# A change to a kernel

A Trainium2 kernel in raw Bass. Each change is traced through the code before it is run; then its result is given, and at the end why.

## The inputs

From the reference program:

~~~python
kernel_name = 'mk_early_fusion_embed_d2_tok_img768_r4_f64e65'
~~~

The reference program's inputs, by name, type and shape:

~~~text
x: float32 [8, 2, 128, 128]
x_txt: int32 [8, 128]
mask_BS_i2_0: int32 [8, 128]
L0_tok_proj_w: float32 [192, 512]
L0_tok_proj_b: float32 [192]
L0_tok_pos_emb: float32 [1, 64, 192]
L0_txt_token_table: float32 [8000, 192]
L0_txt_segm_table: float32 [3, 192]
L0_attn_W_biv: float32 [192, 192]
L0_attn_b_biv: float32 [192]
L0_attn_W_decay: float32 [1, 192]
L0_attn_b_decay: float32 [1]
L0_attn_W_in: float32 [192, 192]
L0_attn_b_in: float32 [192]
L0_ffn_router_w: float32 [192, 8]
L0_ffn_router_b: float32 [8]
L0_ffn_w1: float32 [8, 192, 288]
L0_ffn_b1: float32 [8, 288]
L0_ffn_w2: float32 [8, 288, 192]
L0_ffn_b2: float32 [8, 192]
L1_attn_qkv_w: float32 [576, 192]
L1_attn_proj_w: float32 [192, 192]
L1_attn_proj_b: float32 [192]
L1_ffn_ln_gamma: float32 [192]
L1_ffn_ln_beta: float32 [192]
L1_ffn_router_w: float32 [192, 8]
L1_ffn_w1: float32 [8, 192, 768]
L1_ffn_w2: float32 [8, 768, 192]
~~~

## The kernel

This version passes the check below. Parts that the changes do not touch are left out, as marked.

~~~python
from contextlib import ExitStack
import numpy as np
import concourse.bass as bass
from concourse import mybir
F32 = mybir.dt.float32
BF16 = mybir.dt.bfloat16
F16 = mybir.dt.float16
I32 = mybir.dt.int32
U32 = mybir.dt.uint32
ALU = mybir.AluOpType
ACT = mybir.ActivationFunctionType
AX = mybir.AxisListType.X
P = 128
B, NPATCH, NTXT, D = 8, 64, 128, 192
T = NPATCH + NTXT
NTOK = B * T
NJ = NTOK // P
NPJ = B * NPATCH // P
KC = 96
NK = D // KC
PD = 512
VOCAB, NSEG = 8000, 3
NB = D // 3
NCH = 4
NE = 8
TOPK = 2
NA = TOPK * NJ
NT = NTOK * TOPK // P + NE - 1
GR = 64
NT0 = -(-(NTOK * TOPK // GR + NE - 1) * GR // P)
NTS = (NT0, NT)
# ... lines 32 to 36 left out
NH, HD = 12, 16
ROWS = 1 + NTOK
NPAD = 8
OROWS = NTOK + NPAD * P
EPS = 1e-5
TCH = 64
NCHUNK = T // TCH
PBLK = (8,) * 7
PAIRS = sum(PBLK)
PAIR0 = T - 2 * PAIRS
RING = 4
NWARM = 12
YRING = 8
NV = 2
C1 = 3.140625
C2 = np.pi - C1
MAGIC = 1.5 * 2.0 ** 23
C_ID, C_IOTA, C_MASK = 0, P, 2 * P
KV = KC + KC // HD
C_THR = C_MASK + KV
C_RST = C_THR + NJ
C_TOK = C_RST + NE * NJ
C_PADQ = C_TOK + NA
C_EPS, C_HPI, C_PART, C_MAGIC = C_PADQ + 32, C_PADQ + 33, C_PADQ + 34, C_PADQ + 35
C_EPS2 = C_MAGIC + 2
C_TOK1 = C_EPS2 + 1
C_LAND = C_TOK1 + NA
C_PAD1 = C_LAND + 32
NCON0 = C_PAD1 + 32
C_TRI, C_ONE = NCON0, NCON0 + P
NCONST = NCON0 + 2 * P
LANDED = [16 * (sum(1 for n in range(NT0) if n % YRING == (i - 1) % YRING) + (i - 1) // YRING + 1) if i else 16
          for i in range(32)]
LAND = (min(LANDED[1:]) - 16, max(LANDED))
WQ = 3 * D + NE + 1
DL = D + NE
WKV = D + DL
def build(nc, x, out):
    ctx = ExitStack()
    with ctx:
        def sb(name, shape, dt=F32):
            return ctx.enter_context(nc.sbuf_tensor(name, shape, dt))
        def sem(name):
            return ctx.enter_context(nc.semaphore(name))
        class Chain:
            def __init__(self, eng, s):
                self.eng, self.sem, self.n = eng, s, 0
            def __call__(self, ins):
                self.n += 1
                ins.then_inc(self.sem, 1)
                self.eng.wait_ge(self.sem, self.n)
        DX = D + 64
        D2 = DX + TOPK
        xd = [nc.dram_tensor(f"xn_rows{l}", [ROWS, w], F32, kind="Internal").ap() for l, w in enumerate((D, D2))]
        ybuf = nc.dram_tensor("expert_rows", [TOPK * NTOK + 32 * P, D], F32, kind="Internal").ap()
# ... lines 92 to 154 left out
        def carve(reg, n):
            nonlocal o
            o += n
            return reg[:, o - n:o]
# ... lines 159 to 164 left out
        U = NCH * TCH
        def unit(v, n):
            return v.rearrange("p (c a t) -> p c a t", c=n, a=NCH)
        class Buffers:
            def __init__(self, front, back):
                at = 0
                def take(v, n):
                    nonlocal at
                    at += n * U
                    return unit(v[:, at - n * U:at], n)
                self.sq, self.th, self.rk = take(front, 3), take(front, 2), take(front, 1)
                self.trig, self.fq, self.rd, self.cs = take(front, 3), take(front, 2), take(front, 1), take(front, 1)
                at = 0
                self.v, self.vv, self.qk = take(back, 3), take(back, 3), take(back, 3)
                self.nn, self.yy = self.qk[:, 0:2], self.qk[:, 2:3]
        negI = carve(reg1, P)
        halfI = carve(reg1, P)
        LW = P + 2 * NE
        idw = carve(reg1, 3 * LW).rearrange("p (c w) -> p c w", c=3)
        basew = carve(reg1, NCH * 3 * 2 * NE).rearrange("p (t c w) -> p t c w", t=NCH, c=3)
        ODD = (0, 8, 24, 41)
        NODD = ODD[-1]
# ... lines 187 to 193 left out
        def of_pairs(v, first, n):
            return v[:, first * 48:(first + n) * 48].rearrange("p (i a r c) -> p i a r c", a=NCH, r=3, c=4)
# ... lines 196 to 198 left out
        PAIR_BANK = (0, 6, 7, 4, 5, 6, 7)
# ... lines 200 to 251 left out
        psum = ctx.enter_context(nc.psum_tensor("bank", [P, 8 * 512], F32))
        bank = [psum[:, 512 * i:512 * (i + 1)] for i in range(8)]
# ... lines 254 to 293 left out
        att_ones = sem("att_ones"); base1_ready = sem("base1_ready"); pr_read = sem("pr_read")
        kv_mm = sem("kv_mm"); k_ev = sem("k_ev"); v_ev = sem("v_ev"); q_mm = sem("q_mm"); q_ev = sem("q_ev")
        bb_ready = sem("bb_ready"); bias_mm = sem("bias_mm"); rwg_ready = sem("rwg_ready")
        st_mm = sem("st_mm"); st_ev = sem("st_ev"); nd_mm = sem("nd_mm"); att_ready = sem("att_ready")
# ... lines 298 to 301 left out
        NPAIR = NJ // 2
        NBP = B // 2
        SLOTS = 32
        NGRP = T // SLOTS
        ring = [bank[2 + b][:, :].rearrange("p (t a c) -> p t a c", a=NCH, c=4) for b in range(2)]
        def slot(i):
            g, s = divmod((i - 1) % (2 * SLOTS), SLOTS)
            return ring[g][:, s]
        LG_BANK = 6
        X_BANKS = (0, 2)
        XF_BANKS = (0, 2)
        H_BANKS = 2
        Y_BANKS = ((6, 7), (0, 1))
        TB = (0, 1, 4, 5)
        PR_BANK = [(4, 7), (4, 7), (4, 7), (0, 1)]
        NAACT, NAP = 10, (13, 12)
# ... lines 318 to 320 left out
        BIV_BANK, DEC_BANK, INJ_BANK = (6, 7, 0), 1, (4, 5, 6)
        RECIP_AT = 18
        XT_BASE = {1: 0, 2: NPAIR, 3: NPAIR + 2}
        def trio(i):
            return [i, NPJ + 2 * i, NPJ + 2 * i + 1]
        GROUPS = {1: [list(range(4 * g, 4 * g + 4)) for g in range(3)],
                  2: [list(range(NPJ)), list(range(NPJ, NJ))]}
        ACC = ((0, 2), (2, 4), (4, 8), (8, 12))
        GROUPS[3] = [list(range(*ab)) for ab in ACC]
        LN_BASE = {1: 0, 2: 3, 3: 5, 4: 5 + len(ACC)}
        GROUPS[4] = [trio(i) for i in range(NBP)]
        def ln_sem(n, g):
            return LN_BASE[n] + g + 1
        def ln_cols(n, g):
            if n == 3:
                return slice(*ACC[g])
            if n == 2:
                return slice(GROUPS[2][g][0], GROUPS[2][g][-1] + 1)
            m = len(GROUPS[n][0])
            return slice(m * g, m * g + m)
        def tok_rows(dram, first=0):
            return dram[first:first + NTOK, :].rearrange("(j p) n -> p j n", p=P)
        b3 = [P, 3, NCH, TCH]
        def chunk(v, c):
            return v[..., c * TCH:(c + 1) * TCH]
        def dec2(c, n):
            return chunk(dec, c).unsqueeze(1).to_broadcast([P, n, NCH, TCH])
        def entries(c, sl):
            return Mf[:, sl, :, c * TCH:(c + 1) * TCH]
        def theta2(ns, eng, link, c):
            S = sets[c]
            eng.wait_ge(sq_ready, c + 1)
            link(ns.tensor_tensor(S.th[:, 0], S.sq[:, 0], S.sq[:, 1], ALU.add))
            ns.tensor_tensor(S.th[:, 0], S.th[:, 0], S.sq[:, 2], ALU.add).then_inc(th2_ready, 1)
        def squares_of(act, c):
            nc.scalar.activation(sets[c].sq, chunk(biv, c) if c else biv0, ACT.Square).then_inc(sq_ready, 1)
        def theta_of(act, c):
            S = sets[c]
            act.wait_ge(th2_ready, c + 1)
            nc.scalar.activation(S.th[:, 1], S.th[:, 0], ACT.Sqrt, scale=0.25).then_inc(th_ready, 1)
        def root_of(act, c):
            act.wait_ge(twice_ready, 1)
            nc.scalar.activation(sets[c].rd[:, 0], chunk(dec, c), ACT.Sqrt).then_inc(rd_ready, 1)
        def turns_of(act, link, c):
            S = sets[c]
            act.wait_ge(th_ready, c + 1)
            link(nc.scalar.activation(S.yy[:, 0], S.th[:, 1], ACT.Identity, bias=con[:, C_MAGIC:C_MAGIC + 1],
                                      scale=float(1.0 / np.pi)))
            link(nc.scalar.activation(S.yy[:, 0], S.yy[:, 0], ACT.Identity, bias=con[:, C_MAGIC + 1:C_MAGIC + 2]))
            nc.scalar.activation(S.nn[:, 0], S.yy[:, 0], ACT.Copy, scale=-C1)
            nc.scalar.activation(S.nn[:, 1], S.yy[:, 0], ACT.Copy, scale=-C2).then_inc(turns_ready, 1)
        def trig_of(act, link, c):
            sine_of(act, c)
            cosine_of(act, link, c)
        def sine_of(act, c):
            S = sets[c]
            act.wait_ge(y_ready, c + 1)
            nc.scalar.activation(S.trig[:, 0], S.yy[:, 0], ACT.Sin).then_inc(sin_ready, 1)
        def cosine_of(act, link, c):
            S = sets[c]
            link(nc.scalar.activation(S.trig[:, 1], S.yy[:, 0], ACT.Abs))
            nc.scalar.activation(S.trig[:, 2], S.trig[:, 1], ACT.Sin, bias=con[:, C_HPI:C_HPI + 1],
                                 scale=-1.0).then_inc(trig_ready, 1)
        def recip_of(dve, V, link, c):
            S = sets[c]
            dve.wait_ge(th_ready, c + 1)
            link(V.tensor_scalar(S.rk[:, 0], S.th[:, 1], 2.0, 1e-8, ALU.mult, ALU.max))
            V.reciprocal(S.rk[:, 0], S.rk[:, 0]).then_inc(rk_ready, 1)
        def turns(l, i, ring):
            return l * sum(1 for n in range(NT0) if n % ring == i % ring) + i // ring
        def wait_scatters(eng, l):
            for s in range(YRING):
                eng.wait_ge(scat[s], 16 * sum(1 for n in NTS[0:l + 1] for i in range(n) if i % YRING == s))
        def load_acc(eng, p):
            wait_scatters(eng, 0)
            buf = (xn, a1)[p]
            rows = tok_rows(ybuf, p * NTOK)
            for g, ab in enumerate(ACC):
                js = slice(*ab)
                eng.dma_start(buf[:, js, :], rows[:, js, :]).then_inc(acc_ld[g], 16)
# ... lines 401 to 469 left out
        def _(pool):
# ... lines 471 to 479 left out
            G = nc.gpsimd
            def angle_left(c):
                S = sets[c]
                pool.wait_ge(turns_ready, c)
                link(G.tensor_tensor(S.nn[:, 0], S.nn[:, 0], S.th[:, 1], ALU.add))
                G.tensor_tensor(S.yy[:, 0], S.nn[:, 0], S.nn[:, 1], ALU.add).then_inc(y_ready, 1)
            def quaternion(c):
                S = sets[c]
# ... lines 488 to 542 left out
            def route_share(l):
                G = nc.gpsimd
                pool.wait_ge(slot_ready, l + 1)
                for a in range(NAACT, NAP[l]):
                    G.tensor_scalar(oneA[:, a, :], iotab[:, :], slf[:, 2, a:a + 1], None,
                                    ALU.is_equal).then_inc(oneP_ready, 1)
            def expert_dma(l):
                def gather(i):
                    if i >= RING:
                        pool.wait_ge(tx_ev if l else tx_mm, l * NT0 + i - RING + 1)
                    pool.indirect_dma_start(xs[:, i % RING, 0:(D, D2)[l]], None, xd[l],
                                            bass.IndirectOffsetOnAxis(ap=idxs[:, i:i + 1], axis=0)
                                            ).then_inc(xs_ready[i % RING], 16)
# ... lines 556 to 603 left out
        def _(act):
# ... lines 605 to 612 left out
            def ln_std(n, g):
                m = ln_sem(n, g)
                js = ln_cols(n, g)
                act.wait_ge(var_ready, m)
                if n == 4:
                    nc.scalar.activation(sd2[:, 1, js], mv[:, js, 1], ACT.Sqrt, bias=con[:, C_EPS2:C_EPS2 + 1],
                                         scale=1.0 + EPS)
                nc.scalar.activation(sd2[:, 0, js] if n == 4 else std[:, js], mv[:, js, 1], ACT.Sqrt,
                                     bias=con[:, C_EPS:C_EPS + 1]).then_inc(std_ready, 1)
            def ln_norm(n, g, src):
                act.wait_ge(rstd_ready, ln_sem(n, g))
                if n == 2 and g == 0:
                    for i in range(4):
                        last = nc.scalar.activation(nmr[:, i:i + 1], mv[:, i, 0:1], ACT.Identity, scale=rstd[:, i:i + 1])
                    link(last)
                    link(nc.scalar.activation(nmr[:, 0:4], nmr[:, 0:4], ACT.Copy, scale=-1.0))
                for j, i in zip(GROUPS[n][g], range(NJ)[ln_cols(n, g)]):
                    nc.scalar.activation(xn[:, j, :], src[:, j, :], ACT.Identity,
                                         bias=nmr[:, i:i + 1], scale=rstd[:, i:i + 1]).then_inc(xn_ready, 1)
            ln_std(1, 0)
            ln_norm(1, 0, h)
            def squares_q0(c):
                act.wait_ge(q0_ready, c)
                nc.scalar.activation(sets[c].cs[:, 0], sets[c].fq[:, 1], ACT.Square).then_inc(cs_ready, 1)
            def keep_decay(n, ps, t0, t1):
                act.wait_ge(proj_mm, n)
                nc.scalar.activation(dec[:, :, t0:t1], ps, ACT.Tanh, scale=0.5).then_inc(ev_act, 1)
            def keep_injection(n, cc, ps, t0, t1):
                act.wait_ge(proj_mm, n)
                nc.scalar.activation(Mt[:, t0:t1, :, cc, 3].rearrange("p t a -> p a t"), ps, ACT.Copy).then_inc(ev_act, 1)
            def text(bk):
                return bank[bk][:, :].rearrange("p (a t) -> p a t", a=NCH)
            def text_injection(cc):
                keep_injection(12 + cc, cc, text(INJ_BANK[cc]), NPATCH, T)
            def xt_evac(q):
                act.wait_ge(xt_psum, q + 1)
                col = 256 * (q % NPAIR)
                nc.scalar.activation(xT[0:KC, :, col:col + 256],
                                     bank[q % 2][0:KC, :].rearrange("p (k t) -> p k t", k=NK),
                                     ACT.Copy).then_inc(xT_ready, 1)
            def norm5(i):
                act.wait_ge(rstd_ready, ln_sem(4, i))
                for n, j in enumerate(trio(i)):
                    q = 3 * i + n
                    nc.scalar.activation(xn[:, j, :], h[:, j, :], ACT.Identity, bias=nm2[:, 1, q:q + 1],
                                         scale=rs2[:, 1, q:q + 1]).then_inc(xn5_ready, 1)
# ... lines 659 to 710 left out
            def squares_v(c):
                act.wait_ge(v_ready, c)
                nc.scalar.activation(sets[c].sq, sets[c].v, ACT.Square).then_inc(sqv_ready, 1)
            def keep_diagonal(c):
                act.wait_ge(asm_mm, 4 * (c - 1) + 1)
                nc.scalar.activation(entries(c, slice(0, 6, 5)),
                                     bank[4][:, :].rearrange("p (e a t) -> p e a t", e=2, a=NCH), ACT.Copy)
                nc.scalar.activation(entries(c, slice(10, 11)),
                                     bank[7][:, 0:U].rearrange("p (e a t) -> p e a t", e=1, a=NCH),
                                     ACT.Copy).then_inc(diag_ev, 1)
            def keep_pairs(b):
                act.wait_ge(pair_mm, b + 1)
                nc.scalar.activation(comp[b].rearrange("p i a r c -> p (i a r c)"), bank[PAIR_BANK[b]][:, 0:48 * PBLK[b]],
                                     ACT.Copy).then_inc(pair_ready, 1)
            def keep_off(c):
                for r, (bk, sl) in enumerate(((5, slice(1, 5, 3)), (6, slice(6, 10, 3)), (4, slice(2, 9, 6)))):
                    if (c, r) == (2, 2):
                        keep_pairs(0)
                    act.wait_ge(asm_mm, 4 * (c - 1) + 2 + r)
                    nc.scalar.activation(entries(c, sl), bank[bk][:, :].rearrange("p (e a t) -> p e a t", e=2, a=NCH),
                                         ACT.Copy).then_inc(off_ev, 1)
                act.wait_ge(diag_ev, c)
                act.wait_ge(off_ev, 3 * c)
                act.sem_inc(m_ready, 1)
# ... lines 735 to 771 left out
            def route_share(l):
                act.wait_ge(slot_ready, l + 1)
                for half in range(2):
                    a0, a1_ = half * NAACT // 2, (half + 1) * NAACT // 2
                    for a in range(a0, a1_):
                        last = nc.scalar.activation(oneA[:, a, :], iotab[:, :], ACT.Abs, bias=slf[:, 2, a:a + 1],
                                                    scale=-1.0)
                    link(last)
                    nc.scalar.activation(oneA[:, a0:a1_, :], oneA[:, a0:a1_, :], ACT.Relu,
                                         bias=con[:, C_ONE:C_ONE + 1], scale=-1.0).then_inc(oneS_ready, 1)
            def experts(l, func, hid):
                def nonlin(i, p):
                    act.wait_ge(g1_mm, l * NT0 + i + 1)
                    if hid == HID0:
                        nc.scalar.activation(hact2[:, p, 0:hid], bank[2 + p][:, 0:hid], func).then_inc(act_done, 1)
                    else:
                        half = hid // 2
                        nc.scalar.activation(hT2[:, p, 0:half], bank[2 + 2 * p][:, 0:half], func)
                        nc.scalar.activation(hT2[:, p, half:hid], bank[3 + 2 * p][:, 0:half],
                                             func).then_inc(act_done, 1)
                def copy_w1(i, p):
                    e = act.value_load(et[0:1, i:i + 1], min_val=0, max_val=NE - 1)
                    nc.scalar.activation(w1r[:, p, W1R // 2:W1R],
                                         w1b.rearrange("p e f -> p (e f)")[:, bass.ds(e * W1R + W1R // 2, W1R // 2)],
                                         ACT.Copy).then_inc(w1r_act, 1)
                    return e
                def copy_w2(i, p, e):
                    if i >= 2:
                        act.wait_ge(g2_mm, l * NT0 + i - 1)
                    nc.scalar.activation(w2r[:, p, :],
                                         w2b.rearrange("p e c n -> p (e c n)")[:, bass.ds(e * W2R, W2R)],
                                         ACT.Copy).then_inc(w2r_act, 1)
                def upper_w1(i):
                    e = act.value_load(et[0:1, 2 * i + 1:2 * i + 2], min_val=0, max_val=NE - 1)
                    if i >= 3:
                        act.wait_ge(g1_mm, i - 2)
                    nc.scalar.activation(w1u[:, i % 3, :],
                                         w1a.rearrange("p e k f -> p (e k f)")[:, bass.ds(e * W1U, W1U)],
                                         ACT.Copy).then_inc(w1r_act, 1)
                    return e
                def upper_w2(i, e):
                    if i >= 2:
                        act.wait_ge(g2_mm, i - 1)
                    nc.scalar.activation(w2u[:, i % 2, :],
                                         w2a.rearrange("p e c n -> p (e c n)")[:, bass.ds(e * W2U, W2U)],
                                         ACT.Copy).then_inc(w2r_act, 1)
# ... lines 818 to 859 left out
            def xt3_evac(q):
                act.wait_ge(xt_psum, XT_BASE[3] + q + 1)
                nc.scalar.activation(xT3[:, q, :], bank[q % 2][:, 0:3 * P], ACT.Copy).then_inc(xT_ready, 1)
            def v_evac(g):
                for r in range(2):
                    act.wait_ge(k_ev, 2 * g + r + 1)
                    ps, q = two_banks[1 + r], 2 * g + r
                    c = slice(6 * r, 6 * r + 4, 3) if g == 0 else slice(3 * q - 5, 3 * q - 3)
                    nc.scalar.activation(lgx[:, c, :], ps[:, :, 2 * D:WKV], ACT.Copy).then_inc(l3_ev, 1)
                    nc.scalar.activation(vb4[:, 2 * q:2 * q + 2, :, 0:KC],
                                         ps[:, :, D:2 * D].rearrange("p j (a n) -> p j a n", a=NK),
                                         ACT.Copy).then_inc(v_ev, 1)
            for q in range(2):
                ln_std(3, q)
# ... lines 874 to 882 left out
            def att_evac(i):
                act.wait_ge(at_mm, i + 1)
                t = NPJ + 2 * i
                nc.scalar.activation(attT[0:KC, :, t * P:(t + 2) * P],
                                     bank[5][0:KC, :].rearrange("p (g t) -> p g t", g=NK), ACT.Copy).then_inc(at_ev, 1)
                nc.scalar.activation(attT[0:KC, :, i * P:(i + 1) * P],
                                     bank[6][0:KC, 0:2 * P].rearrange("p (g t) -> p g t", g=NK),
                                     ACT.Copy).then_inc(at_ev, 1)
# ... lines 891 to 913 left out
        def _(dve):
            link = Chain(dve, dve_self)
            V = nc.vector
# ... lines 917 to 930 left out
            def ln_start(n, g, src, ahead=0):
                cols = list(zip(GROUPS[n][g], range(NJ)[ln_cols(n, g)]))
                for j, i in cols[ahead:]:
                    last = V.bn_stats(st[:, i, :], src[:, j, :])
                link(last)
                for j, i in cols:
                    last = V.bn_aggr(mv[:, i, :], st[:, i, :])
                last.then_inc(var_ready, 1)
# ... lines 939 to 953 left out
            def xt_evac_pair(n, q):
                dve.wait_ge(xt_psum, XT_BASE[n] + q + 1)
                V.tensor_copy(xT[0:KC, :, 256 * q:256 * q + 256],
                              bank[q % 2][0:KC, :].rearrange("p (k t) -> p k t", k=NK)).then_inc(xT_ready, 1)
# ... lines 958 to 968 left out
            def text_rows(q):
                V.tensor_tensor(h[:, NPJ + 2 * q:NPJ + 2 * q + 2, :],
                                bank[4 + q][:, 0:2 * D].rearrange("p (a n) -> p a n", a=2),
                                sinpos[:, :].unsqueeze(1).to_broadcast([P, 2, D]), ALU.add).then_inc(seg_ev, 1)
            def add_tokens(q):
                dve.wait_ge(gath[q], 32)
                dve.wait_ge(seg_ev, q + 1)
                js = slice(NPJ + 2 * q, NPJ + 2 * q + 2)
                link(V.tensor_tensor(h[:, js, :], h[:, js, :], xn[:, js, :], ALU.add))
# ... lines 978 to 989 left out
            def number_tokens(c):
                V.tensor_scalar(tokb[:, 0:NJ], con[:, c:c + NJ], partb[:, 0:1], None, ALU.add)
                V.tensor_scalar(tokb[:, NJ:NA], con[:, c:c + NJ], partb[:, 0:1], -1.0, ALU.add, ALU.mult)
# ... lines 993 to 1001 left out
            S = setA
# ... lines 1003 to 1038 left out
            def product(t, entries, s, half):
                ch = slice(2 * half, 2 * half + 2)
                if s:
                    dve.wait_ge(scan_self[half], 2 * s)
                turn = entries[:, ch, :, 0:3]
                V.tensor_tensor(turn, turn, slot(t)[:, ch, 0:3].unsqueeze(2).to_broadcast([P, 2, 3, 3]),
                                ALU.mult).then_inc(scan_self[half], 1)
            def total(t, entries, s, half):
                ch = slice(2 * half, 2 * half + 2)
                dve.wait_ge(scan_self[half], 2 * s + 1)
                V.tensor_reduce(slot(t)[:, ch, 0:3], entries[:, ch], AX, ALU.add).then_inc(scan_self[half], 1)
            def pair_steps(b):
                dve.wait_ge(pair_ready, b + 1)
                for i in range(PBLK[b]):
                    p = sum(PBLK[:b]) + i
                    t, s = PAIR0 + 2 * p, PAIR0 + p
                    for half in range(2):
                        product(t, comp[b][:, i], s, half)
                    if t % SLOTS == 0:
                        dve.wait_ge(hist_copied, t // SLOTS - 1)
                    for half in range(2):
                        total(t + 2, comp[b][:, i], s, half)
            def steps(t0, n):
                for t in range(t0, t0 + n):
                    for half in range(2):
                        product(t, Mt[:, t], t, half)
                    if t % SLOTS == 0 and t >= 2 * SLOTS:
                        dve.wait_ge(hist_copied, t // SLOTS - 1)
                    for half in range(2):
                        total(t + 1, Mt[:, t], t, half)
# ... lines 1069 to 1098 left out
            def top_two(js, is_last):
                for j in js:
                    last = V.max(mx[:, j, :], lgs[:, j, :])
                link(last)
                for j in js:
                    last = V.max_index(ix[:, j, :], mx[:, j, :], lgs[:, j, :])
                if is_last:
                    link(last)
# ... lines 1107 to 1110 left out
                    def norm_logits(c, sums):
                        n = [P, c.stop - c.start, NE]
                        link(V.tensor_tensor(corr[:, c, :], rsum[:, 0:1, :].to_broadcast(n),
                                             mv[:, c, 0:1].to_broadcast(n), ALU.mult))
                        link(V.tensor_tensor(lgs[:, c, :], sums, corr[:, c, :], ALU.subtract))
                        link(V.tensor_tensor(lgs[:, c, :], lgs[:, c, :], rstd[:, c].unsqueeze(2).to_broadcast(n), ALU.mult))
                        link(V.tensor_tensor(lgs[:, c, :], lgs[:, c, :], rsum[:, 1:2, :].to_broadcast(n), ALU.add))
# ... lines 1118 to 1140 left out
                def exponents():
                    V.tensor_tensor(ex[:, :, 0:NE], lgs[:, :, :], m0.to_broadcast(b12), ALU.subtract)
                    V.tensor_tensor(ex[:, :, NE:NE + 2], mx[:, :, 0:2], m0.to_broadcast([P, NJ, 2]),
                                    ALU.subtract).then_inc(ex_in, 1)
                def gates():
                    dve.wait_ge(ex_out, l + 1)
                    link(V.tensor_reduce(sm[:, 0, :], ex[:, :, 0:NE], AX, ALU.add))
                    link(V.reciprocal(sm[:, 1, :], sm[:, 0, :]))
                    link(V.tensor_tensor(gate[:, :, :], ex[:, :, NE:NE + 2].rearrange("p j k -> p k j"),
                                         sm[:, 1:2, :].to_broadcast([P, 2, NJ]), ALU.mult))
# ... lines 1151 to 1208 left out
                def experts_of_slots(n, ev):
                    be = [1, n, NE]
                    link(V.tensor_tensor(ev, iota[0:1, 0:n].unsqueeze(2).to_broadcast(be),
                                         te[0:1, 1, 1:NE + 1].unsqueeze(1).to_broadcast(be), ALU.is_ge))
                    link(V.tensor_reduce(etf[:, 0, 0:n], ev, AX, ALU.add))
                    link(V.tensor_scalar(etf[:, 1, 0:n], etf[:, 0, 0:n], float(NE - 1), None, ALU.min))
                    return V.tensor_copy(et[:, 0:n], etf[:, 1, 0:n])
# ... lines 1216 to 1266 left out
                def copy_w(i, p):
                    e = dve.value_load(et[0:1, i:i + 1], min_val=0, max_val=NE - 1)
                    V.tensor_copy(w1r[:, p, 0:W1R // 2],
                                  w1b.rearrange("p e f -> p (e f)")[:, bass.ds(e * W1R, W1R // 2)]
                                  ).then_inc(w1r_dve, 1)
                def evac_h(i, p):
                    dve.wait_ge(th_mm, l * NT0 + i + 1)
                    V.tensor_copy(hTs[0:hc, p, 0:nhc * P].rearrange("p (c s t) -> p c s t", c=nhc, s=2),
                                  two_banks[H_BANKS][0:hc, :, 0:nhc * GR].rearrange("p s (c t) -> p c s t", c=nhc)
                                  ).then_inc(th_ev, 1)
                def evac_y(i):
                    s = i % YRING
                    dve.wait_ge(g2_mm, l * NT0 + i + 1)
                    if i >= YRING:
                        dve.wait_ge(scat[s], 16 * turns(l, i, YRING))
                    if l == 0:
                        V.tensor_copy(ys[:, s, :], bank[6 + i % 2][:, 0:D]).then_inc(y_ev, 1)
                    else:
                        y0, y1 = (bank[b][:, 0:D] for b in Y_BANKS[i == NT - 1])
                        link(V.tensor_scalar(ys[:, s, :], y0, gs[:, i:i + 1], None, ALU.mult))
                        V.scalar_tensor_tensor(out=ys[:, s, :], in0=y1, scalar=gs[:, i:i + 1],
                                               in1=ys[:, s, :], op0=ALU.mult, op1=ALU.add).then_inc(y_ev, 1)
# ... lines 1289 to 1337 left out
            def k_evac(g):
                for r in range(2):
                    dve.wait_ge(kv_mm, 2 * g + r + 1)
                    q = 2 * g + r
                    V.tensor_scalar(kb[:, 2 * q:2 * q + 2, :], two_banks[1 + r][:, :, 0:D],
                                    0.0, float(HD) ** -0.5, ALU.max, ALU.add).then_inc(k_ev, 1)
            def q_evac(g):
                dve.wait_ge(q_mm, g + 1)
                qv = qT[:, :, 512 * g:512 * g + 512].rearrange("p m (r a t) -> p m r a t", r=2, a=2)
                for a in range(2):
                    V.tensor_scalar(qv[:, :, :, a], bank[6 + a][0:KC, :].rearrange("p (m r t) -> p m r t", m=2, r=2),
                                    0.0, float(HD) ** -0.5, ALU.max, ALU.add).then_inc(q_ev, 1)
            def state(i):
                dve.wait_ge(st_mm, i + 1)
                if i >= 2:
                    dve.wait_ge(nd_mm, i - 1)
                for a in range(2):
                    ins = V.tensor_tensor(kvm[:, i % 2, 2 * a:2 * a + 2],
                                          bank[a][0:KC, 0:2 * KV].rearrange("p (g n) -> p g n", g=NK),
                                          con[0:KC, C_MASK:C_MASK + KV].unsqueeze(1).to_broadcast([KC, NK, KV]),
                                          ALU.mult)
                ins.then_inc(st_ev, 1)
# ... lines 1360 to 1391 left out
            def add_att(i):
                dve.wait_ge(pr_mm, i + 1)
                t = NPJ + 2 * i
                b0, b1 = (bank[n] for n in PR_BANK[i])
                txt = b1[:, 0:2 * DL].rearrange("p (j n) -> p j n", j=2)
                V.tensor_tensor(h[:, i, :], h[:, i, :], b0[:, 0:D], ALU.add)
                V.tensor_tensor(lgs[:, 3 * i, :], b0[:, D:DL], base[:, 3 * i, :], ALU.add).then_inc(h_ready, 1)
                V.tensor_tensor(h[:, t:t + 2, :], h[:, t:t + 2, :], txt[:, :, 0:D], ALU.add)
                V.tensor_tensor(lgs[:, 3 * i + 1:3 * i + 3, :], txt[:, :, D:DL], base[:, 3 * i + 1:3 * i + 3, :],
                                ALU.add).then_inc(h_ready, 1)
                dve.wait_ge(h_ready, 2 + 2 * i + 2)
                ln_start(4, i, h)
            def shift(i0, i1):
                c = slice(3 * i0, 3 * i1)
                dve.wait_ge(var_ready, ln_sem(4, i1 - 1))
                n = [P, 3 * (i1 - i0), NE]
                link(V.tensor_tensor(corr[:, c, :], rsum[:, 0:1, :].to_broadcast(n), mv[:, c, 0:1].to_broadcast(n),
                                     ALU.mult))
                if i1 < NBP:
                    link(V.tensor_tensor(lgs[:, c, :], lgs[:, c, :], corr[:, c, :], ALU.subtract))
            def scale(i0, i1):
                c = slice(3 * i0, 3 * i1)
                n = [P, 3 * (i1 - i0), NE]
                link(V.tensor_tensor(lgs[:, c, :], lgs[:, c, :], rs2[:, 1, c].unsqueeze(2).to_broadcast(n), ALU.mult))
                link(V.tensor_tensor(lgs[:, c, :], lgs[:, c, :], rsum[:, 1:2, :].to_broadcast(n), ALU.add))
# ... lines 1417 to 1467 left out
        def _(pe):
            MM = nc.tensor.matmul
            def keep_busy(n, bk):
                for _ in range(n):
                    MM(bank[bk][:, :], con[:, 0:P // 2].bitcast(BF16), con[:, 0:2 * P].bitcast(BF16), start=True, stop=True)
            def rows(k, biased=True):
                return KC + 1 if (k == NK - 1 and biased) else KC
# ... lines 1475 to 1497 left out
            def tokens(q):
                pe.wait_ge(gath[q], 32)
                MM(bank[4 + q][:, 0:2 * D], ident, xn[:, NPJ + 2 * q:NPJ + 2 * q + 2, :].rearrange("p j n -> p (j n)"),
                   start=False, stop=True).then_inc(tok_mm, 1)
# ... lines 1502 to 1522 left out
            def logits():
                pe.wait_ge(pair_ready, len(PBLK))
                pe.wait_ge(xT_ready, XT_BASE[2] + 2)
                for j in range(NPJ):
                    for k in range(NK):
                        ins = MM(bank[LG_BANK][:, j * NE:(j + 1) * NE], xT[0:KC, k, j * P:(j + 1) * P],
                                 rw0[0:KC, k, :], start=(k == 0), stop=(k == NK - 1))
                ins.then_inc(lg_mm, 1)
# ... lines 1531 to 1558 left out
                def expert_of(i):
                    return pe.value_load(et[0:1, 2 * i:2 * i + 1], min_val=0, max_val=NE - 1)
# ... lines 1561 to 1610 left out
                def t_h(i, p):
                    pe.wait_ge(act_done, i + 1)
                    if i >= 1:
                        pe.wait_ge(th_ev, i)
                    for c in range(nhc):
                        for a in range(2):
                            rs = slice(GR * a, GR * a + GR)
                            ins = nc.tensor.transpose(two_banks[H_BANKS][0:hc, a, GR * c:GR * c + GR],
                                                      hact2[rs, p, c * hc:(c + 1) * hc],
                                                      con[rs, C_ID + GR * a:C_ID + GR * a + GR])
                    ins.then_inc(th_mm, 1)
# ... lines 1622 to 1681 left out
            def project(ps, cc, w, first, n):
                for k in range(NK):
                    r = rows(k)
                    for hf in range(2):
                        ins = MM(ps[64 * hf:64 * hf + 64, :], wst[0:r, k, cc, w:w + 64],
                                 xT[0:r, k, first + n * hf:first + n * hf + n], start=(k == 0), stop=(k == NK - 1))
                ins.then_inc(proj_mm, 1)
            def early(v):
                return v.rearrange("p a t -> p (a t)")
# ... lines 1691 to 1694 left out
            pe.wait_ge(ld_wst, 48)
            pe.wait_ge(ones_ready, 1)
            pe.wait_ge(xT_ready, 2)
            for cc in range(3):
                project(early(biv0[:, cc]), cc, 0, 0, U)
            tokens(2)
            tokens(3)
            t_pair(1, 2)
            t_pair(1, 3)
            pe.wait_ge(seg_ev, 2)
            for cc in range(3):
                project(early(inj0[:, cc]), cc, 64, 0, U)
            project(early(dec0), 3, 0, 0, U)
            pe.wait_ge(seg_ev, 4)
            keep_busy(12, 6)
            t_pair(1, 4)
            t_pair(1, 5)
            keep_busy(7, 6)
            pe.wait_ge(xT_ready, NPAIR)
            for cc in range(3):
                project(bank[BIV_BANK[cc]], cc, 0, NPJ * P, 512)
            project(bank[DEC_BANK], 3, 0, NPJ * P, 512)
            for cc in range(3):
                if cc < 2:
                    pe.wait_ge(ev_act, 3 + cc)
                else:
                    pe.wait_ge(ev_biv, 1)
                project(bank[INJ_BANK[cc]], cc, 64, NPJ * P, 512)
            pe.wait_ge(ld_rt, 16 * 7)
            pe.wait_ge(ld_con1, 16)
            pe.wait_ge(ev_biv, 3)
            for j in range(NPJ, NJ):
                for k in range(NK):
                    MM(bank[0][:, (j - NPJ) * NE:(j - NPJ + 1) * NE], xT[0:KC, k, j * P:(j + 1) * P], rw0[0:KC, k, :],
                       start=(k == 0), stop=(k == NK - 1))
            n = (NJ - NPJ) * NE
            for k in range(NK):
                MM(bank[0][:, n:n + NE], con[0:KC, C_ONE:C_ONE + P], rw0[0:KC, k, :], start=(k == 0), stop=(k == NK - 1))
            MM(bank[0][:, n + NE:n + 2 * NE], xT[KC:KC + 1, 1, 0:P], rw0[KC:KC + 1, 1, :],
               start=True, stop=True).then_inc(sums_mm, 1)
            pe.wait_ge(ev_act, 5)
            keep_busy(24, 1)
            pe.wait_ge(ev_act, 8)
            def pair_sums(b):
                n, i0 = PBLK[b], PAIR0 + 2 * sum(PBLK[:b])
                bk = bank[PAIR_BANK[b]][:, 0:48 * n]
                if 1 <= b <= 4:
                    pe.wait_ge(off_ev if b != 2 else diag_ev, (0, 5, 2, 6, 4)[b])
                elif b > 4:
                    pe.wait_ge(pair_ready, b - 3)
                for k in range(3):
                    pe.wait_ge(term_ready, 3 * b + k + 1)
                    MM(bk, ident, term[b % 2][k][:, 0:n].rearrange("p i a r c -> p (i a r c)"), start=(k == 0), stop=False)
                MM(bk.rearrange("p (i a r c) -> p i a r c", a=NCH, r=3, c=4)[:, :, :, :, 3], ident,
                   Mt[:, i0 + 1:i0 + 2 * n:2, :, :, 3], start=False, stop=True).then_inc(pair_mm, 1)
            def assemble(c):
                S = sets[c]
                def pair_of(bk, n=2):
                    return bank[bk][:, 0:n * U].rearrange("p (e a t) -> p e a t", e=n, a=NCH)
                if c == 1:
                    pe.wait_ge(neg_ready, 1)
                else:
                    pe.wait_ge(m_ready, c)
                pe.wait_ge(cs_ready, c + 1)
                for bk, n in ((4, 2), (7, 1)):
                    MM(pair_of(bk, n), halfI, dec2(c, n), start=True, stop=False)
                    MM(pair_of(bk, n), ident, S.cs[:, 0:1].to_broadcast([P, n, NCH, TCH]), start=False, stop=False)
                pe.wait_ge(sqv_ready, c)
                MM(pair_of(4), ident, S.sq[:, 0:2], start=False, stop=True)
                MM(pair_of(7, 1), ident, S.sq[:, 2:3], start=False, stop=True).then_inc(asm_mm, 1)
                pe.wait_ge(vv_ready, c)
                for r, (bk, minus) in enumerate(((5, 0), (6, 0), (4, 1))):
                    if r == 2:
                        if c == 2:
                            pair_sums(0)
                        pe.wait_ge(diag_ev, c)
                    MM(pair_of(bk), ident, S.vv[:, r:r + 1].to_broadcast([P, 2, NCH, TCH]), start=True, stop=False)
                    if r == 0:
                        pe.wait_ge(qk_ready, c)
                    s = (r + 2) % 3
                    for e in range(2):
                        ins = MM(pair_of(bk)[:, e], negI if e == minus else ident, S.qk[:, s], start=False, stop=(e == 1))
                    ins.then_inc(asm_mm, 1)
            def patches_back():
                pe.wait_ge(hist_copied, NPATCH // SLOTS)
                for q in range(2):
                    for c in range(3):
                        for a in range(2):
                            ins = MM(bank[q][NPATCH * a:NPATCH * (a + 1), c * P:(c + 1) * P],
                                     hist[:, 1:NPATCH + 1, 2 * q + a, c], ident, start=True, stop=True)
                    ins.then_inc(back_mm, 1)
            assemble(1)
            assemble(2)
            pe.wait_ge(pair_ready, 1)
            patches_back()
            pair_sums(1)
            t_pair(2, 0)
            t_pair(2, 1)
            for b in range(2, len(PBLK)):
                pair_sums(b)
            pe.wait_ge(xT_ready, XT_BASE[2] + 2)
            pe.wait_ge(pair_ready, 5)
            pe.wait_ge(base_ready, 1)
            def by_component(ch):
                return bank[TB[ch]][:, 0:3 * LW].rearrange("p (c w) -> p c w", c=3)
            for ch in range(NCH):
                for f in range(2):
                    MM(by_component(ch)[:, :, 64 * f:64 * f + 64], ident,
                       h[:, NPJ + ch + 4 * f, :].rearrange("p (n c) -> p c n", c=3), start=(f == 0), stop=False)
                MM(by_component(ch)[:, :, P:LW], ident, basew[:, ch], start=False, stop=False)
            pe.wait_ge(pair_ready, 7)
            keep_busy(5, 7)
            logits()
            keep_busy(5, 7)
            pe.wait_ge(ld_idw, 16)
            pe.wait_ge(odd_ready, 2)
            pe.wait_ge(hist_copied, NGRP)
            for ch in range(NCH):
                for c in range(3):
                    ins = MM(by_component(ch)[:, c, :], hist[:, NPATCH + 1:T + 1, ch, c], idw[:, c, :],
                             start=False, stop=(c == 2))
                ins.then_inc(back_mm, 1)
            ranks(0)
            experts(0, HID0, HC0, w1a, w2a, True)
            pe.wait_ge(bb_ready, 1)
            pe.wait_ge(ld_attn, 16 * 8)
            for v in range(3):
                for k in range(NK):
                    lhs = (con[0:KC, C_ONE:C_ONE + P], xTs[0:KC, 0, k, :], xTs[0:KC, 1, k, :])[v]
                    MM(bank[7][:, v * NE:(v + 1) * NE], lhs, (rw1 if v == 1 else rwg)[0:KC, k, :],
                       start=(k == 0), stop=(k == NK - 1))
            for m in range(NK):
                for k in range(NK):
                    ins = MM(bank[7][0:KC, (3 + m) * NE:(4 + m) * NE], prn[:, k, m * KC:(m + 1) * KC], rwg[:, k, :],
                             start=(k == 0), stop=(k == NK - 1))
            ins.then_inc(bias_mm, 1)
            keep_busy(18, 6)
            t_pair(3, 0)
            def kv_mms(g):
                if g:
                    pe.wait_ge(k_ev, 2 * g)
                    pe.wait_ge(v_ev, 2 * g)
                def whole(r):
                    q = 2 * g + r
                    pe.wait_ge(xT_ready, XT_BASE[3] + q + 1)
                    for a in range(2):
                        MM(bank[2 + 2 * r + a][:, 0:WKV], xT3[:, q, 2 * a * P:(2 * a + 1) * P],
                           qkvw[:, a, D:D + WKV], start=True, stop=False)
                def halves(r):
                    for a in range(2):
                        rs = slice(64 * a, 64 * a + 64)
                        ins = MM(bank[2 + 2 * r + a][:, 0:WKV], xT3[rs, 2 * g + r, P:2 * P],
                                 qkvw[rs, 2, D:D + WKV], start=False, stop=True)
                    ins.then_inc(kv_mm, 1)
                whole(0)
                if g == 0:
                    t_pair(3, 1)
                halves(0)
                whole(1)
                halves(1)
            def q_mms(g):
                if g:
                    pe.wait_ge(q_ev, 2 * g)
                else:
                    pe.wait_ge(rwg_ready, 1)
                def half(m):
                    return slice(m * 2 * P, (m + 1) * 2 * P)
                for m in range(2):
                    for a in range(2):
                        MM(bank[6 + a][0:KC, half(m)], qkvw[:, a, m * KC:(m + 1) * KC],
                           xT3[:, 2 * g:2 * g + 2, 2 * a * P:(2 * a + 1) * P], start=(m == 0), stop=False)
                for m in range(2):
                    for a in range(2):
                        rs = slice(64 * a, 64 * a + 64)
                        ins = MM(bank[6 + a][0:KC, half(m)], qkvw[rs, 2, m * KC:(m + 1) * KC],
                                 xT3[rs, 2 * g:2 * g + 2, P:2 * P], start=False, stop=(m == 1))
                ins.then_inc(q_mm, 1)
            def sums(i):
                pe.wait_ge(att_ones, 1)
                pe.wait_ge(k_ev, 2 * (1 + i // 2) + 2)
                pe.wait_ge(v_ev, 2 * (1 + i // 2) + 2)
                if i == 0:
                    pe.wait_ge(xT_ready, XT_BASE[3] + NPAIR)
                else:
                    pe.wait_ge(st_ev, i)
                for a in range(2):
                    b = NPJ + 2 * i + a
                    for g in range(NK):
                        MM(bank[a][0:KC, g * KV:(g + 1) * KV], kb[:, b, g * KC:(g + 1) * KC], vb[:, 2 * b + g, :],
                           start=(g == 0), stop=False)
                for g in range(NK):
                    for a in range(2):
                        ph = slice(NPATCH * a, NPATCH * a + NPATCH)
                        ins = MM(bank[a][0:KC, g * KV:(g + 1) * KV], kb[ph, i, g * KC:(g + 1) * KC],
                                 vb[ph, 2 * i + g, :], start=False, stop=(g == NK - 1))
                ins.then_inc(st_mm, 1)
            def numden(i):
                pe.wait_ge(st_ev, i + 1)
                pe.wait_ge(q_ev, 2 * (1 + i // 2) + 2)
                if i == 0:
                    pe.wait_ge(k_ev, 6)
                    pe.wait_ge(v_ev, 6)
                else:
                    pe.wait_ge(att_ready, 2 * i)
                for a in range(2):
                    for g in range(NK):
                        q0 = P * i + NPATCH * a
                        MM(bank[3][NPATCH * a:NPATCH * (a + 1), g * KV:(g + 1) * KV], qT[:, g, q0:q0 + NPATCH],
                           kvm[:, i % 2, 2 * a + g, :], start=True, stop=True)
                for a in range(2):
                    for g in range(NK):
                        q0 = P * (NPJ + 2 * i + a)
                        ins = MM(bank[2][:, (2 * a + g) * KV:(2 * a + g + 1) * KV], qT[:, g, q0:q0 + P],
                                 kvm[:, i % 2, 2 * a + g, :], start=True, stop=True)
                ins.then_inc(nd_mm, 1)
            def t_trio(src, i, b0, b1):
                for k in range(NK):
                    for a in range(2):
                        nc.tensor.transpose(b0[0:KC, (2 * k + a) * P:(2 * k + a + 1) * P],
                                            src[:, NPJ + 2 * i + a, k * KC:(k + 1) * KC], ident)
                    ins = nc.tensor.transpose(b1[0:KC, k * P:(k + 1) * P], src[:, i, k * KC:(k + 1) * KC], ident)
                return ins
            def t_att(i):
                pe.wait_ge(att_ready, 2 * i + 2)
                if i == 0:
                    pe.wait_ge(q_ev, 6)
                else:
                    pe.wait_ge(at_ev, 2 * i)
                t_trio(att, i, bank[5], bank[6]).then_inc(at_mm, 1)
            def out_proj(i):
                pe.wait_ge(at_ev, 2 * i + 2)
                if 0 < i < NBP - 1:
                    pe.wait_ge(h_ready, 2 + 2 * i)
                b0, b1 = (bank[n] for n in PR_BANK[i])
                for bk, j in zip((b0[:, 0:DL], b1[:, 0:DL], b1[:, DL:2 * DL]), trio(i)):
                    for g in range(NK):
                        ins = MM(bk, attT[0:rows(g), g, j * P:(j + 1) * P], prw[0:rows(g), g, :],
                                 start=(g == 0 and i < NBP - 1),
                                 stop=(g == NK - 1 and (i < NBP - 1 or j != NPJ + 2 * i)))
                ins.then_inc(pr_mm, 1)
            def rows_ahead(i):
                pe.wait_ge(st_ev, NBP)
                pe.wait_ge(base1_ready, 1)
                b0, b1 = (bank[n] for n in PR_BANK[i])
                for n, (bk, j) in enumerate(zip((b0[:, 0:DL], b1[:, 0:DL], b1[:, DL:2 * DL]), trio(i))):
                    MM(bk[:, 0:D], ident, h[:, j, :], start=(n < 2), stop=False)
                    MM(bk[:, D:DL], ident, base[:, 3 * i + n, :], start=False, stop=False)
            for g in range(2):
                kv_mms(g)
                if g == 0:
                    q_mms(0)
                t_pair(3, 2 * g + 2)
                t_pair(3, 2 * g + 3)
                if g:
                    q_mms(g)
            sums(0)
            kv_mms(2)
            numden(0)
            sums(1)
            q_mms(2)
            t_att(0)
            numden(1)
            sums(2)
            out_proj(0)
            t_att(1)
            numden(2)
            sums(3)
            out_proj(1)
            t_att(2)
            numden(3)
            out_proj(2)
            t_att(3)
            rows_ahead(3)
            out_proj(3)
            ranks(1)
            experts(1, HID1, HC1, w1b, w2b, False)
def constants():
    c = np.zeros((P, NCONST), np.float32)
    p = np.arange(P)
    c[:, C_ID:C_ID + P] = np.eye(P)
    c[:, C_TRI:C_TRI + P] = (p[:, None] < p[None, :]).astype(np.float32) - 1.0
    c[:, C_ONE:C_ONE + P] = 1.0
    e = np.arange(KC)
    c[:KC, C_MASK:C_MASK + KC] = e[:, None] // HD == e[None, :] // HD
    c[:KC, C_MASK + KC:C_MASK + KV] = e[:, None] // HD == np.arange(KC // HD)[None, :]
    c[:, C_IOTA:C_IOTA + P] = p[None, :]
    c[:, C_THR:C_THR + NJ] = P * np.arange(NJ)[None, :]
    c[:, C_RST:C_RST + NE * NJ] = (np.arange(NE * NJ) % NJ != 0)[None, :]
    c[:, C_TOK:C_TOK + NA] = P * np.arange(NA)[None, :]
    c[:, C_PADQ:C_PADQ + 32] = TOPK * NTOK + 1 + P * np.arange(32)[None, :] + p[:, None]
    c[:, C_LAND:C_LAND + 32] = np.array(LANDED)[None, :]
    c[:, C_PAD1:C_PAD1 + 32] = NTOK + 1 + P * (np.arange(32) % NPAD)[None, :] + p[:, None]
    c[:, C_EPS] = EPS
    c[:, C_HPI] = np.pi / 2
    c[:, C_PART] = p
    c[:, C_MAGIC] = MAGIC
    c[:, C_MAGIC + 1] = -MAGIC
    c[:, C_EPS2] = EPS * EPS
    order = np.array([j for i in range(B // 2) for j in (i, NPJ + 2 * i, NPJ + 2 * i + 1)])
    c[:, C_TOK1:C_TOK1 + NA] = P * np.concatenate([order, NJ + order])[None, :]
    pos = np.arange(NTXT, dtype=np.float32)[:, None]
    i = np.arange(D, dtype=np.float32)[None, :]
    angle = pos / np.power(np.float32(10000.0), (np.floor(i / np.float32(2.0)) * np.float32(2.0) / np.float32(D)))
    sinpos = np.where(np.arange(D) % 2 == 0, np.sin(angle), np.cos(angle)).astype(np.float32)
    return c, sinpos
def kernel(**inp):
    import concourse.bacc as bacc
    from concourse.bass_utils import run_bass_kernel_spmd
    a = {k: np.asarray(v) for k, v in inp.items()}
    con, sinpos = constants()
    arr = {"consts": con, "sinpos": sinpos}
    n = 128 // 16
    patches = a["x"].reshape(B, 2, n, 16, n, 16).transpose(0, 1, 2, 4, 3, 5).reshape(B * NPATCH, PD).T
    arr["patchT"] = patches
    arr["projT"] = a["L0_tok_proj_w"].T
    arr["projb"] = a["L0_tok_proj_b"].reshape(D)
    arr["pos"] = a["L0_tok_pos_emb"].reshape(NPATCH, D)
    arr["labels"] = a["mask_BS_i2_0"].reshape(B * NTXT)
    arr["ids"] = a["x_txt"].T
    arr["table"] = a["L0_txt_token_table"]
    arr["segm"] = a["L0_txt_segm_table"]
    wb = a["L0_attn_W_biv"].reshape(NB, 3, D).transpose(2, 1, 0)
    wi = a["L0_attn_W_in"].reshape(NB, 3, D).transpose(2, 1, 0)
    wd = np.repeat(a["L0_attn_W_decay"].T, P, axis=1).reshape(D, 1, P)
    arr["wst"] = np.concatenate([np.concatenate([wb, wi], axis=2), wd], axis=1)
    bb = a["L0_attn_b_biv"].reshape(NB, 3).T
    bi = a["L0_attn_b_in"].reshape(NB, 3).T
    bd = np.repeat(a["L0_attn_b_decay"], P).reshape(1, P)
    arr["wst_b"] = np.concatenate([np.concatenate([bb, bi], axis=1), bd], axis=0)[None]
    arr["rw0"], arr["rb0"] = a["L0_ffn_router_w"], a["L0_ffn_router_b"].reshape(1, NE)
    idw = np.zeros((P, 3, P + 2 * NE), np.float32)
    idw[:, :, 0:P] = np.eye(P)[:, None, :]
    rw = a["L0_ffn_router_w"].reshape(NB, 3, NE)
    idw[0:NB, :, P:P + NE] = rw
    idw[NB:P, :, P + NE:] = rw
    arr["idw"] = idw.reshape(P, -1)
    arr["w1a"], arr["b1a"] = a["L0_ffn_w1"], a["L0_ffn_b1"]
    arr["w2a"], arr["b2a"] = a["L0_ffn_w2"], a["L0_ffn_b2"]
    arr["qkvT"] = np.concatenate([a["L1_attn_qkv_w"].T, a["L1_ffn_router_w"], a["L1_ffn_ln_gamma"].reshape(D, 1)], axis=1)
    arr["prT"], arr["prN"] = a["L1_attn_proj_w"].T, a["L1_attn_proj_w"]
    arr["prb"] = a["L1_attn_proj_b"].reshape(1, D)
    g = a["L1_ffn_ln_gamma"].reshape(NK, KC).T
    be = a["L1_ffn_ln_beta"].reshape(NK, KC).T
    arr["gb"] = np.stack([g, be, a["L1_attn_proj_b"].reshape(NK, KC).T], axis=1)
    arr["gb2"] = np.stack([np.concatenate([v.reshape(NK3, 64).T, np.roll(v.reshape(NK3, 64), -1, axis=0).T], axis=0)
                           for v in (a["L1_ffn_ln_gamma"], a["L1_ffn_ln_beta"])], axis=1)
    arr["rw1"] = a["L1_ffn_router_w"]
    arr["w1b"], arr["w2b"] = a["L1_ffn_w1"], a["L1_ffn_w2"]
    nc = bacc.Bacc("TRN2", target_bir_lowering=False, num_devices=1)
    arrays, aps = {}, {}
    for k, v in arr.items():
        v = np.ascontiguousarray(v)
        arrays["in_" + k] = v
        aps[k] = nc.dram_tensor("in_" + k, v.shape, mybir.dt.from_np(v.dtype), kind="ExternalInput").ap()
    out = nc.dram_tensor("out", (OROWS, D), F32, kind="ExternalOutput").ap()
    build(nc, aps, out)
    r = run_bass_kernel_spmd(nc, [arrays], core_ids=[0])
    rows = r.results[0]["out"][0:NTOK].reshape(NJ, P, D)
    patches = rows[0:NPJ].reshape(B, NPATCH, D)
    return np.concatenate([patches, rows[NPJ:NJ]], axis=1)
~~~

## The check

Each version is built for the chip and then run in the instruction-level simulator with its race detector on. The run must end, and the outputs must be finite and agree with the reference within bounds. A version can fail by a data race, a semaphore race, a deadlock, NaN or inf, wrong values, a read of memory that it has not written, or a refusal by the build. The simulator fills memory that was never written with NaN and refuses most reads of bytes that still belong to an earlier tile.

## Change 1, to the kernel above

~~~diff
--- before.py
+++ after.py
@@ -1892,8 +1892,8 @@
                 pe.wait_ge(st_ev, i + 1)
                 pe.wait_ge(q_ev, 2 * (1 + i // 2) + 2)
                 if i == 0:
-                    pe.wait_ge(k_ev, 6)
-                    pe.wait_ge(v_ev, 6)
+                    pe.wait_ge(k_ev, 5)
+                    pe.wait_ge(v_ev, 5)
                 else:
                     pe.wait_ge(att_ready, 2 * i)
                 for a in range(2):
@@ -1917,6 +1917,8 @@
             def t_att(i):
                 pe.wait_ge(att_ready, 2 * i + 2)
                 if i == 0:
+                    pe.wait_ge(k_ev, 6)
+                    pe.wait_ge(v_ev, 6)
                     pe.wait_ge(q_ev, 6)
                 else:
                     pe.wait_ge(at_ev, 2 * i)
@@ -1952,8 +1954,8 @@
             numden(0)
             sums(1)
             q_mms(2)
+            numden(1)
             t_att(0)
-            numden(1)
             sums(2)
             out_proj(0)
             t_att(1)
~~~

### Trace

1. Hunks in order.
 - Hunk 1, `numden(i)` with i == 0: the waits on `k_ev` and `v_ev` drop from 6 to 5. Touched: banks 2 and 3, written there.
 - Hunk 2, `t_att(0)`: gains waits `k_ev` 6 and `v_ev` 6 ahead of `q_ev` 6. Touched: banks 5 and 6.
 - Hunk 3: `numden(1)` moves ahead of `t_att(0)` on the PE queue. Touched: banks 2, 3, `kvm[:, 1]`, `qT`, `att_ready`, `nd_mm`.

2. Hunk 1: what does count 5 cover? `k_evac(g)` increments `k_ev` once per r, with q = 2g + r. Count 1 is g=0 r=0, count 4 is g=1 r=1, count 5 is g=2 r=0, count 6 is g=2 r=1. `v_evac` counts `v_ev` the same way.
 `kv_mms(2)` writes `bank[2 + 2 * r + a]`: r=0 uses banks 2 and 3, r=1 uses banks 4 and 5. The readers take `two_banks[1 + r]`, and r=0 pairs with banks 2 and 3.
 Does `numden(0)` touch 4 or 5? Its outputs are `bank[3][NPATCH * a:...]` and `bank[2][:, ...]` only. At count 5 both readers of banks 2 and 3 are finished. The `lgx` copy precedes the `v_ev` copy on ScalarE, whose queue the Trainium skill calls strict FIFO.

3. While `numden(0)` writes banks 2 and 3, VectorE and ScalarE may still read banks 4 and 5 for r=1. Is that a bank conflict? The Trainium skill's PSUM page defines collisions per bank and quadrant; different banks run clean. No overlap here.

4. Who next leans on the old 6 before `t_att(0)`?
 - `sums(1)`: its own waits are 2*(1+0)+2 = 4 on both semaphores. It reads `kb` slots 6, 7 and 1; counts 1 to 4 fill slots 0 to 7. Output banks 0 and 1, guarded by `st_ev` 1.
 - `q_mms(2)`: banks 6 and 7, guarded by `q_ev` 4; it reads `xT3`, already covered by `XT_BASE[3] + NPAIR` in `sums(0)`.
 - `numden(1)`: banks 2 and 3 again, not 4 or 5.
 None needs count 6.

5. Hunk 2: `t_att(0)` calls `t_trio(att, i, bank[5], bank[6])`. Bank 5 was read by r=1 of g=2, released by counts 6; bank 6 by `q_evac(2)`, whose increments a=0 and a=1 end at `q_ev` 6. All three waits stand in front of the transposes. `out_proj(0)`, using `PR_BANK[0]` = (4, 7), comes later on the same queue, so banks 4 and 7 are also released. `sums(2)` waits for 2*(1+1)+2 = 6 by itself.

6. Hunk 3: are the inputs of `numden(1)` ready without `t_att(0)` ahead? It waits `st_ev` 2 (`kvm[:, 1]` from `state(1)`), `q_ev` 4 and `att_ready` 2.
 Its `qT` columns are 128..255 and, for slots 6 and 7, 768..1023. `q_evac(0)` fills 0..511, `q_evac(1)` fills 512..1023. Count 4 covers both.
 `q_evac(2)` may now run alongside, writing columns 1024..1535 and reading banks 6 and 7; both are disjoint from this access.

7. Can `numden(1)` overwrite banks 2 and 3 while the first ratio still reads them? `pe.wait_ge(att_ready, 2 * i)` gives 2, the same count `t_att(0)` used to demand beforehand. The body of `ratio` is left out, but the next ratio depends on the second `nd_mm`, so the first two counts belong to i=0. When `t_att(0)` tests 2 afterwards, PE has already observed it; later increments cannot make it pass early. `t_att(1)` wants 4, and `numden(2)` still follows it.

8. Does the swap close a cycle? `numden(1)` needs `st_ev` 2: `state(1)` waits only for `st_mm` 2 (no `nd_mm` wait as i < 2), given by `sums(1)`, issued earlier. `q_ev` and `att_ready` need `q_mms` and `numden(0)`, also earlier. `t_att(0)` feeds `at_mm`, which the printed `att_evac(0)` on ScalarE awaits, then `at_ev` for `out_proj(0)`. `add_att(0)` needs `pr_mm`, and `out_proj(0)` follows `sums(2)`, which already needed `st_ev` 2, so `state(1)` must precede `add_att(0)`. The VectorE calling order is partly left out; no printed line makes `state(1)` depend on `at_mm` or `at_ev`.

9. `state(2)` waits `nd_mm` 1 and `state(3)` waits 2, protecting `kvm` slots 0 and 1; the counts still come from `numden(0)` and `numden(1)` in that order. `t_att(0)` reads `att` rows of trio 0, while the second ratio, now able to overlap it, concerns trio 1 (slots 1, 6, 7 against 0, 4, 5).

10. Forecast: no fault found. The riskiest new access is the write of bank 2 and 3 by `numden(0)` at count 5, closed by the r=0 mapping of `two_banks[1 + r]`; the bank 5 write is closed by the moved waits for 6. The version is expected to pass.

Verdict before the run: it passes the check (chance of passing: 93 in 100).

### Result

The version passed the check. It also gave the right result on a Trainium2 chip.

## Why change 1 passed

A near version failed with a data race:

~~~text
PsumBankConflict: PSUM bank conflict (core 0): PE WRITE(bank) and the earlier Activation READ(bank) both use PSUM bank 5, partitions 0-31, and nothing orders them: the earlier instruction is Activation instruction #258 and engine PE is only synchronized with Activation instructions through #256.
Prior Instruction I-2291 : ACT Activation out=[dt.float32@reg2_set+7416:[[9216, 128], [102, 4], [1, 96]]] in=[dt.float32@bank_set+2240:[[4096, 128], [512, 2], [1, 192]], 0, 1, 0] func=ActivationFunctionType.Copy  update:S[v_ev]++1
[cut]
~~~

From that version to this one:

~~~diff
--- before.py
+++ after.py
@@ -1918,4 +1918,6 @@
                 pe.wait_ge(att_ready, 2 * i + 2)
                 if i == 0:
+                    pe.wait_ge(k_ev, 6)
+                    pe.wait_ge(v_ev, 6)
                     pe.wait_ge(q_ev, 6)
                 else:
~~~

The riskiest access is the transpose in `t_att(0)`: `t_trio(att, i, bank[5], bank[6])` overwrites bank 5, which `v_evac(2)` still reads at r=1. After `numden(0)` drops to count 5, PE knows only that r=0 (banks 2 and 3, all that `numden` writes) is drained. The moved `pe.wait_ge(k_ev, 6)` and `pe.wait_ge(v_ev, 6)` in front of the transposes release banks 4 and 5. `sums(2)` also waits for 6, but comes after `t_att(0)`.

The near version lacks exactly those two lines and fails there. Its message gives a ScalarE read at `bank_set+2240`, which is 4*512+192 elements, `[512, 2], [1, 192]`: columns `D:2 * D` of banks 4 and 5, incrementing `v_ev`. That is the r=1 value copy; PE was synchronized through #256, the reader is #258. The PE writer is not named; likely a `t_att(0)` transpose into bank 5. In the kernel before the change, 6 in `numden(0)` ahead of `t_att(0)` covered it.

The deciding rule is from the Trainium skill's PSUM page and the message: two engines must not touch one bank and quadrant unordered; different banks are free. The near version on a chip: not run.

The trace in hindsight. The forecast was right. Step 5 decided it: bank 5 is released by the moved waits for 6, and the near version without them races on bank 5. Step 2 rests on `two_banks`, whose definition is not printed; the message's offset supports its r=1 half, banks 4 and 5. Step 7 rests on the left-out `ratio` for what `att_ready` 2 means, and step 8 on a partly left-out VectorE order; the pass shows neither a race nor a deadlock there in the simulator, and the chip run gave the right result.

To carry over. When a PSUM release wait is lowered at one PE step and the full count moved later, list which banks each count frees, and check that the full count stands before the first PE write to the banks the lower count leaves in use.
